# A change to a kernel

A Trainium2 kernel in raw Bass. Each change is traced through the code before it is run; then its result is given, and at the end why.

## The inputs

From the reference program:

~~~python
kernel_name = 'mk_seq_postln_d1_jaxref_r8_6c5482'
~~~

The reference program's inputs, by name, type and shape:

~~~text
L0_attn_x: float32 [32, 256, 128]
L0_attn_W_attn: float32 [384, 128]
L0_attn_W_proj: float32 [128, 128]
L0_attn_lora_attn_A: float32 [128, 64]
L0_attn_lora_attn_B: float32 [64, 384]
L0_attn_lora_proj_A: float32 [128, 64]
L0_attn_lora_proj_B: float32 [64, 128]
L0_attn_bn_gamma: float32 [384]
L0_attn_bn_beta: float32 [384]
L0_ffn_router_ln_scale: float32 [128]
L0_ffn_router_ln_bias: float32 [128]
L0_ffn_router_w: float32 [8, 128]
L0_ffn_router_b: float32 [8]
L0_ffn_expert_ln_scale: float32 [8, 128]
L0_ffn_expert_ln_bias: float32 [8, 128]
L0_ffn_w1: float32 [8, 512, 128]
L0_ffn_b1: float32 [8, 512]
L0_ffn_w2: float32 [8, 128, 512]
L0_ffn_b2: float32 [8, 128]
~~~

## The kernel

This version passes the check below. Parts that the changes do not touch are left out, as marked.

~~~python
from contextlib import ExitStack
import concourse.bass as bass
from concourse import mybir
F32 = mybir.dt.float32
BF16 = mybir.dt.bfloat16
F16 = mybir.dt.float16
I32 = mybir.dt.int32
U32 = mybir.dt.uint32
ALU = mybir.AluOpType
ACT = mybir.ActivationFunctionType
AXX = mybir.AxisListType.X
P = 128
MASKED = -1e30
EPS_BN = 1e-5
EPS_POST = 1e-5
EPS_FFN = 1e-6
class Progress:
    def __init__(self, eng, sem):
        self.eng, self.sem, self.base, self.n = eng, sem, 0, 0
    def did(self, ins):
        ins.then_inc(self.sem, 1)
        self.n += 1
    def settle(self):
        self.eng.wait_ge(self.sem, self.base + self.n)
def wait(eng, sem, value):
    if isinstance(value, int) and value <= 0:
        return
    eng.wait_ge(sem, value)
def run_steps(eng, step, total, unroll, front, back, progress=None, per_step=0):
    loops = (total - front - back) // unroll
    for k in range(front):
        step(k, k % unroll, k // unroll, k)
    if loops:
        start = progress.n if progress else 0
        with eng.Fori(0, loops) as i:
            if progress:
                progress.base = eng.snap(i * (unroll * per_step))
            for j in range(front, front + unroll):
                step(eng.snap(i * unroll + j), j % unroll, eng.snap(i + j // unroll), None)
            if progress:
                assert progress.n - start == unroll * per_step, (progress.n - start, unroll * per_step)
        if progress:
            progress.base, progress.n = 0, start + loops * unroll * per_step
    for k in range(front + loops * unroll, total):
        step(k, k % unroll, k // unroll, k)
def build(nc, x, w_attn, w_proj, la_a, la_b, lp_a, lp_b, gamma, beta, r_ls, r_lb, r_w, r_b,
          e_ls, e_lb, w1, b1, w2, b2, out):
    NB, T, C = x.shape
    E, H, _ = w1.shape
    R = la_a.shape[1]
    HC = H // P
    NTOK = NB * T
    NT = NTOK // P
    TPB = T // P
    CAP = NTOK + P
    DUMMY = E * CAP
    NB0 = 22
    NG = 2 * E
    NTILE = 2 * NT + NG
# ... lines 60 to 62 left out
    queue = nc.dram_tensor("queue", [DUMMY + NG * P, P], F32, kind="Internal").ap()
    yrows = nc.dram_tensor("yrows", [NTILE * P, P], F32, kind="Internal").ap()
    with ExitStack() as ctx:
        def sb(name, shape, dt=F32):
            return ctx.enter_context(nc.sbuf_tensor(name, shape, dt))
        def sem(name):
            return ctx.enter_context(nc.semaphore(name))
        bank = [ctx.enter_context(nc.psum_tensor(f"bank{i}", [P, 512], F32)) for i in range(8)]
        xT = sb("xT", [P, NTOK])
        x_all = sb("x_all", [P, NT, P])
        w1T = sb("w1T", [P, E, H])
        w2T = sb("w2T", [P, E, HC, P])
# ... lines 75 to 81 left out
        def carver(region):
            used = [0]
            def carve(shape):
                n, at = 1, used[0]
                for d in shape[1:]:
                    n *= d
                used[0] += n
                assert used[0] <= region.shape[1]
                names = "abcd"[:len(shape) - 1]
                return region[:, at:at + n].rearrange(f"p ({' '.join(names)}) -> p {' '.join(names)}",
                                                      **dict(zip(names, shape[1:])))
            return carve
        late = carver(xT)
        ident = sb("ident", [P, P])
        ident_b = sb("ident_b", [P, P], BF16)
        mask_b = sb("mask_b", [P, P], BF16)
        before = sb("before", [P, P], F16)
        not_before = sb("not_before", [P, P], F16)
        ones_h = sb("ones_h", [P, P], F16)
        ones = sb("ones", [P, P])
        ones_b = sb("ones_b", [P, P], BF16)
        zeros = sb("zeros", [P, P])
        inv_c = sb("inv_c", [1, P])
# ... lines 105 to 107 left out
        s_const, s_par, s_go = sem("s_const"), sem("s_par"), sem("s_go")
        s_pe, s_dve, s_act, s_pool = sem("s_pe"), sem("s_dve"), sem("s_act"), sem("s_pool")
        CH, RING = 4, 4
        NCH = NT // CH
        xin = sb("xin", [P, RING, CH, 132])
        s_xin = [sem(f"s_xin{i}") for i in range(RING)]
        s_t1, s_cp1 = sem("s_t1"), sem("s_cp1")
        s_ev = [sem("s_ev_act"), sem("s_ev_dve")]
        x_chunks = x.rearrange("b t c -> (b t) c").rearrange("(n j p) c -> n p j c", j=CH, p=P)
        wa = sb("wa", [P, 3, P])
        wp = sb("wp", [P, P])
        aA, aB = sb("aA", [P, R]), sb("aB", [R, 3 * P])
        pA, pB = sb("pA", [P, R]), sb("pB", [R, P])
        gb = sb("gb", [P, 2, 3])
        rls, rlb = sb("rls", [P, 1]), sb("rlb", [P, 1])
        rwT, rb = sb("rwT", [P, E]), sb("rb", [1, E])
        aAT, pAT = sb("aAT", [R, P]), sb("pAT", [R, P])
        wm = sb("wm", [P, 3, P])
        wmT = sb("wmT", [P, 3 * P])
        wn = sb("wn", [P, 3, P])
        cov = sb("cov", [P, P + 1])
        mu_row, nmu_row = sb("mu_row", [1, P]), sb("nmu_row", [1, P])
        scr3 = sb("scr3", [P, 3, P])
        bn = sb("bn", [P, 5, 3])
        s_bnv, s_bnl, s_bnr, s_cv = [sem(n) for n in ("s_bnv", "s_bnl", "s_bnr", "s_cv")]
        wpmT = sb("wpmT", [P, P])
        wp2T = sb("wp2T", [P, P])
        tv_bc = sb("tv_bc", [P, P])
        MT = sb("MT", [P, P])
# ... lines 137 to 141 left out
        rl_bc = sb("rl_bc", [P, P])
        rl_d = sb("rl_d", [P, 1])
        RW = sb("RW", [P, E])
        w_rows = sb("w_rows", [P, 2 * E * H])
        w1n = w_rows[:, 0:E * H].rearrange("p (e k d) -> p e k d", e=E, k=HC)
        w2n = w_rows[:, E * H:2 * E * H].rearrange("p (e h) -> p e h", e=E)
        after_weights = carver(w_rows)
        b1r = sb("b1r", [E * HC, P])
        b1c = sb("b1c", [P, E * HC])
        ls_bc, ld_bc = sb("ls_bc", [P, E * P]), sb("ld_bc", [P, E * P])
        w1s = sb("w1s", [P, HC, P])
        w1k = sb("w1k", [P, HC])
        s_w = [sem("s_w0"), sem("s_w1")]
        s_b1, s_b1t, s_b1c, s_ls, s_ld, s_w1p, s_wt, s_wc = [sem(n) for n in (
            "s_b1", "s_b1t", "s_b1c", "s_ls", "s_ld", "s_w1p", "s_wt", "s_wc")]
        U = 4
# ... lines 158 to 205 left out
        XR = 4
# ... lines 207 to 227 left out
        N_PARAM = 12
        s_own_dve, s_own_pool = sem("s_own_dve"), sem("s_own_pool")
        def own_wait(eng, s_own):
            eng.sem_inc(s_own, 1)
        out_v = out.rearrange("b (j p) c -> b p j c", p=P)
        s_x1, s_b2 = sem("s_x1"), sem("s_b2")
        zero_col = sb("zero_col", [P, 1])
        def x_row(b, t):
            return x_all[:, bass.ds(b * TPB + t, 1), :].rearrange("p a c -> p (a c)")
        block = ctx.enter_context(nc.Block())
        @block.sync
        def _(sp):
            def load_chunk(c, slot):
                sp.dma_start(xin[:, slot, :, 0:P], x_chunks[c]).then_inc(s_xin[slot], 16)
            def load_expert(e, slot, use):
                wait(sp, s_w[slot], use * 32)
                sp.dma_start(w1n[:, bass.ds(e, 1)].rearrange("p a k d -> p (a k) d"),
                             w1[e].rearrange("(k p) d -> p k d", p=P)).then_inc(s_w[slot], 16)
                sp.dma_start(w2n[:, bass.ds(e, 1)].rearrange("p a h -> p (a h)"), w2[e]).then_inc(s_w[slot], 16)
            for c in range(RING):
                load_chunk(c, c)
            sp.dma_start(b1r[:], b1.rearrange("e (k p) -> (e k) p", p=P)).then_inc(s_b1, 16)
            sp.dma_start(ls_bc[:], e_ls.rearrange("e d -> (e d)").partition_broadcast(P)).then_inc(s_ls, 16)
            sp.dma_start(ld_bc[:], e_lb.rearrange("e d -> (e d)").partition_broadcast(P)).then_inc(s_ls, 16)
            for e in range(2):
                load_expert(e, e, 0)
            with nc.allow_non_contiguous_dma(reason="small parameters, transposed"):
                for dst, src in ((wa[:], w_attn.rearrange("(i a) c -> i a c", a=3)), (wp[:], w_proj),
                                 (aA[:], la_a), (aB[:], la_b), (pA[:], lp_a), (pB[:], lp_b),
                                 (gb[:, 0, :], gamma.rearrange("(a p) -> p a", p=P)),
                                 (gb[:, 1, :], beta.rearrange("(a p) -> p a", p=P)),
                                 (rls[:], r_ls.unsqueeze(1)), (rlb[:], r_lb.unsqueeze(1)),
                                 (rb[:], r_b.unsqueeze(0)), (rwT[:], r_w.rearrange("e d -> d e"))):
                    sp.dma_start(dst, src).then_inc(s_par, 16)
            sp.dma_start(b2_bc[:], b2.rearrange("e d -> (e d)").partition_broadcast(P)).then_inc(s_go, 16)
            with sp.Fori(1, NCH // RING) as i:
                for j in range(RING):
                    sp.wait_ge(s_t1, i * RING + (j - RING + 1))
                    sp.wait_ge(s_cp1, i * RING + (j - RING + 1))
                    load_chunk(i * RING + j, j)
                    if j < 2:
                        load_expert(sp.snap(i * 2 + j), j, i)
            wait(sp, s_const, 1)
            sp.dma_start(queue[DUMMY:DUMMY + NG * P, :].rearrange("(a p) c -> p a c", p=P),
                         zeros[:, :].unsqueeze(1).to_broadcast([P, NG, P])).then_inc(s_zero, 16)
            sp.wait_ge(s_pad, 1)
            for e in range(E):
                end = sp.value_load(ends_i[0:1, e:e + 1], min_val=e * CAP, max_val=e * CAP + NTOK)
                sp.dma_start(queue[bass.ds(end, P), :], zeros[:]).then_inc(s_padd, 16)
            for q in range(U):
                sp.wait_ge(s_scat[q], 16 * 2 * TPB * (NB // U))
            sp.wait_ge(s_padd, 16 * E)
            sp.wait_ge(s_zero, 16)
            sp.wait_ge(s_tab, 1)
            def load_rows(j, slot):
                wait(sp, s_gt, j - XR + 1)
                row = sp.value_load(tab_row[0:1, bass.ds(j, 1)], min_val=0, max_val=DUMMY + (NG - 1) * P)
                sp.dma_start(xg[:, slot], queue[bass.ds(row, P), :]).then_inc(s_xg[slot], 16)
            run_steps(sp, lambda k, slot, use, known: load_rows(k, slot), NTILE, XR, XR, 0)
            with sp.Fori(0, NB) as b:
                sp.wait_ge(s_os, b + 1)
                sp.dma_start(out_v[b], x_all[:, bass.ds(b * TPB, TPB), :]).then_inc(s_out, 16)
            sp.wait_ge(s_out, 16 * NB)
        @block.gpsimd
        def _(pool):
# ... lines 293 to 345 left out
            pool.sem_inc(s_b2, 1)
            def scatter_step(b, q, use, known):
                wait(pool, s_pos, b + 1)
                own_wait(pool, s_own_pool)
                for t in range(TPB):
                    for c in range(2):
                        pool.indirect_dma_start(
                            out=queue, out_offset=bass.IndirectOffsetOnAxis(pos_i[:, q, t, c:c + 1], 0),
                            in_=xh[:, q, t, :], in_offset=None).then_inc(s_scat[q], 16)
            run_steps(pool, scatter_step, NB, U, 0, 0)
            def gather_step(b, r, n_tiles):
                wait(pool, s_comb, b - U + 1)
                pool.tensor_copy(yidx[:, r], ypos[:, bass.ds(b * TPB, TPB), :]).then_inc(s_yi, 1)
                wait(pool, s_yi, b + 1)
                own_wait(pool, s_own_pool)
                for t in range(TPB):
                    for c in range(2):
                        pool.indirect_dma_start(
                            out=gy[:, r, t, c, :], out_offset=None, in_=yrows[0:n_tiles * P, :],
                            in_offset=bass.IndirectOffsetOnAxis(yidx[:, r, t, c:c + 1], 0)).then_inc(s_gy[r], 16)
# ... lines 366 to 372 left out
        s_fold_pe, s_fold_dve = sem("s_fold_pe"), sem("s_fold_dve")
        @block.tensor
        def _(pe):
            mm, tr = pe.matmul, pe.transpose
            pe.wait_ge(s_const, 1)
            gram = bank[7][:, 0:P + 1]
            def gram_zero(start):
                return mm(gram, zeros[:], xin[:, 0, 0, 0:P + 1], start=start, stop=not start)
            pe.wait_ge(s_xin[0], 16)
            gram_zero(True)
            def chunk_step(k, q, use, known):
                pe.wait_ge(s_xin[q], use * 16 + 16)
                wait(pe, s_ev[q % 2], use * 2 + q // 2)
                for t in range(CH):
                    tr(bank[q % 2][:, t * P:(t + 1) * P], xin[:, q, t, 0:P], ident[:])
                for t in range(CH):
                    last = mm(gram, xin[:, q, t, 0:P], xin[:, q, t, 0:P + 1], start=False, stop=False)
                last.then_inc(s_t1, 1)
                if known == 0:
                    pe.wait_ge(s_b1, 16)
                    tr(bank[6][:, 0:E * HC], b1r[:], ident[0:E * HC, 0:E * HC]).then_inc(s_b1t, 1)
            run_steps(pe, chunk_step, NCH, RING, RING, 0)
            gram_zero(False)
            groups = iter(range(2 * E))
            def transpose_weights(n):
                for g in [next(groups) for _ in range(n)]:
                    e, which = g // 2, g % 2
                    if which == 0:
                        pe.wait_ge(s_w1p, e + 1)
                        pe.wait_ge(s_w[e % 2], 32 * (e // 2 + 1))
                    wait(pe, s_wc, g - 2)
                    for h in range(HC):
                        last = tr(bank[4 + g % 3][:, h * P:(h + 1) * P],
                                  w1n[:, e, h, :] if which == 0 else w2n[:, e, h * P:(h + 1) * P], ident[:])
                    last.then_inc(s_wt, 1)
            def round_opens(r):
                wait(pe, s_fold_dve, r)
            pe.wait_ge(s_par, 16 * N_PARAM)
            for h in range(2):
                pe.wait_ge(s_ev[h], NCH // 2)
            tr(bank[0][0:R, 0:P], aA[:], ident[:])
            tr(bank[0][0:R, P:2 * P], pA[:], ident[:]).then_inc(s_fold_pe, 1)
            transpose_weights(1)
            round_opens(1)
            mm(bank[1][:, 0:3 * P], aAT[:], aB[:], start=True, stop=True)
            mm(bank[2][:, 0:P], wp[:], ident[:], start=True, stop=False)
            mm(bank[2][:, 0:P], pB[:], pAT[:], start=False, stop=True)
            mm(bank[3][0:1, 0:P], cov[:, P:P + 1], ident[:], start=True, stop=True).then_inc(s_fold_pe, 1)
            transpose_weights(2)
            round_opens(2)
            for a in range(3):
                tr(bank[0][:, a * P:(a + 1) * P], wm[:, a, :], ident[:])
            mm(bank[3][:, P:2 * P], nmu_row[:], mu_row[:], start=True, stop=True)
            mm(bank[2][:, P:2 * P], wp[:], wpmT[:], start=True, stop=True).then_inc(s_fold_pe, 1)
            transpose_weights(1)
            round_opens(3)
            for g in range(3):
                tr(bank[0][:, g * P:(g + 1) * P], wmT[:, g * P:(g + 1) * P], ident[:])
            for g in range(3):
                last = mm(bank[1][:, g * (P + 1):(g + 1) * (P + 1)], wmT[:, g * P:(g + 1) * P], cov[:],
                          start=True, stop=True)
            last.then_inc(s_fold_pe, 1)
            transpose_weights(8)
            round_opens(4)
            mm(bank[2][:, 0:P], wn[:, 0, :], wn[:, 1, :], start=True, stop=True)
            mm(bank[2][:, P:P + 1], wn[:, 1, :], bn[:, 2, 0:1], start=True, stop=True)
            mm(bank[3][:, 0:P], wn[:, 2, :], wp2T[:], start=True, stop=True)
            mm(bank[3][:, P:2 * P], tv_bc[:], wp2T[:], start=True, stop=True)
            mm(bank[3][:, 2 * P:2 * P + E], rl_bc[:], rwT[:], start=True, stop=False)
            mm(bank[3][:, 2 * P:2 * P + E], inv_c[:], rb[:], start=False, stop=True).then_inc(s_fold_pe, 1)
            transpose_weights(4)
            round_opens(5)
            pe.wait_ge(s_wc, 2 * E)
            tally = bank[7][:, 0:TPB * E]
            logits = bank[5][:, T:T + TPB * E]
            def add(t, weights, m, **kw):
                return mm(bank[7][:, t * E:(t + 1) * E], weights[:], m, skip_group_check=True, **kw)
            mm(tally, ones_h[:], base_h[:].rearrange("p t e -> p (t e)"), start=True, stop=False,
               skip_group_check=True)
            def rank_rest(s):
                for t in range(TPB):
                    add(t, not_before, m_sum[:, s, t, :], start=False, stop=False)
                return add(0, ones_h, m_sum[:, s, 1, :], start=False, stop=False)
            def z_and_v(b, s, q):
                pe.wait_ge(s_xts, b + 1)
                wait(pe, s_zs, b)
                mm(bank[0][:, 0:T], MT[:], xTs[:, s, :], start=True, stop=True).then_inc(s_z, 1)
                if isinstance(b, int) and b == 0:
                    pe.wait_ge(s_cv, 1)
                wait(pe, s_vs, b)
                for t in range(TPB):
                    o = bank[1][:, t * P:(t + 1) * P]
                    mm(o, ones_b[:], cv3[:], start=True, stop=False)
                    last = mm(o, xTs[:, s, t * P:(t + 1) * P], wvvT[:], start=False, stop=True)
                last.then_inc(s_v, 1)
            def scores(b, s):
                pe.wait_ge(s_zs, b + 1)
                wait(pe, s_p, b - 1)
                sc = bank[2 + s]
                mm(sc[:, 0:P], ident_b[:], mask_b[:], start=True, stop=False)
                mm(sc[:, 0:P], zT[:, s, 0:P], xTs[:, s, 0:P], start=False, stop=True)
                mm(sc[:, P:2 * P], zT[:, s, P:T], xTs[:, s, 0:P], start=True, stop=True)
                mm(sc[:, 2 * P:3 * P], ident_b[:], mask_b[:], start=True, stop=False)
                mm(sc[:, 2 * P:3 * P], zT[:, s, P:T], xTs[:, s, P:T], start=False, stop=True).then_inc(s_sc, 1)
            def attend_step(k, q, use, known):
                has = {d: known is None or 0 <= known - d < NB for d in (-1, 1, 3, 4)}
# ... lines 479 to 481 left out
                if has[1]:
# ... lines 483 to 539 left out
            def ffn_step(k, q, use, known):
                if known is None or known >= 2:
                    e = pe.value_load(tab_e[0:1, bass.ds(k - 2, 1)], min_val=0, max_val=E - 1)
                if known is None or known < NTILE:
                    pe.wait_ge(s_xg[q], use * 16 + 16)
                    wait(pe, s_gts, k - 1)
                    tr(bank[q % 2][:, 0:P], xg[:, q, :], ident[:]).then_inc(s_gt, 1)
                if known is None or 0 <= known - 1 < NTILE:
                    j, s = k - 1, (q - 1) % 2
# ... lines 549 to 568 left out
        def _(act):
            def cp(out_, in_, bias=0.0):
                return act.activation(out_, in_, ACT.Identity, bias=bias)
            act.preload_act_table_set("natural_log_exp_and_others")
            act.wait_ge(s_const, 1)
            with act.Fori(0, NCH // 2) as i:
                act.wait_ge(s_t1, i * 2 + 1)
                cp(xT[:, bass.ds(i * (2 * CH * P), CH * P)], bank[0][:]).then_inc(s_ev[0], 1)
            for g in range(2 * E):
                act.wait_ge(s_wt, g + 1)
                dst = w2T[:, g // 2].rearrange("p h d -> p (h d)") if g % 2 else w1T[:, g // 2, :]
                cp(dst, bank[4 + g % 3][:], bias=zero_col[:]).then_inc(s_wc, 1)
                if g == 3:
                    act.wait_ge(s_bnv, 1)
                    act.activation(bn[:, 3, :], bn[:, 0, :], ACT.Ln, bias=eps_bn[:]).then_inc(s_bnl, 1)
                    act.wait_ge(s_bnl, 1)
                    act.activation(bn[:, 1, :], bn[:, 3, :], ACT.Exp, scale=-0.5).then_inc(s_bnr, 1)
            for h in range(2):
                act.wait_ge(s_ev[h], NCH // 2)
            act.wait_ge(s_fold_dve, 5)
            def copy_xT(b, s):
                wait(act, s_sc, b - 1)
                cp(xTs[:, s, :], xT[:, bass.ds(b * T, T)]).then_inc(s_xts, 1)
            def copy_z_v(b, q):
                act.wait_ge(s_z, b + 1)
                wait(act, s_sc, b - 1)
                cp(zT[:, q % 2, :], bank[0][:, 0:T], bias=u_z[:]).then_inc(s_zs, 1)
                act.wait_ge(s_v, b + 1)
                wait(act, s_y, b - U + 1)
                cp(vs[:, q % U].rearrange("p t c -> p (t c)"), bank[1][:, 0:T]).then_inc(s_vs, 1)
            def attend_step(k, q, use, known):
                has = {d: known is None or 0 <= known - d < NB for d in (-2, -1, 0, 1, 2, 3)}
                if known == 0:
# ... lines 602 to 604 left out
                if has[0]:
# ... lines 606 to 611 left out
                    act.activation(pr[:, s, 1:3, :].rearrange("p t c -> p (t c)"), bank[2 + s][:, P:3 * P], ACT.Exp,
                                   bias=nmax[:, s, 1:2], accum_out=rsum[:, q % U, 1:2]).then_inc(s_p, 1)
                if has[1]:
                    b, s = k - 1, (q - 1) % 2
                    act.wait_ge(s_pt, b + 1)
                    wait(act, s_y, b - 1)
                    cp(prT[:, s].rearrange("p t c -> p (t c)"), bank[4][:, 0:3 * P]).then_inc(s_pts, 1)
                if has[-1]:
                    copy_z_v(k + 1, q + 1)
                if has[3]:
                    b, s = k - 3, (q - 3) % 2
                    act.wait_ge(s_xht, b + 1)
                    wait(act, s_lg, b - 1)
                    cp(xhT[:, s].rearrange("p t c -> p (t c)"), bank[6][:, 0:T], bias=one_col[:]).then_inc(s_xhts, 1)
                if has[-2]:
                    copy_xT(k + 2, q % 2)
# ... lines 628 to 639 left out
            run_steps(act, attend_step, NB + 3, U, 5, 3)
            act.wait_ge(s_gd, 1)
            act.activation(gates[:, :, 1], gd[:], ACT.Exp).then_inc(s_ge, 1)
            def ffn_step(k, q, use, known):
                if known is None or known < NTILE:
                    act.wait_ge(s_gt, k + 1)
                    wait(act, s_h, k - 1)
                    cp(xgT[:, q % 2, :], bank[q % 2][:, 0:P], bias=one_col[:]).then_inc(s_gts, 1)
                if known is None or known >= 3:
                    j, slot = k - 3, (q - 3) % XR
                    act.wait_ge(s_yy, j + 1)
                    wait(act, s_yo[slot], (use if q == 3 else use - 1) * 16)
                    cp(ysb[:, slot, :], bank[4 + (q - 3) % 2][:, 0:P], bias=zero_col[:]).then_inc(s_ys, 1)
                if known is None or 0 <= known - 1 < NTILE:
                    j, s = k - 1, (q - 1) % 2
# ... lines 655 to 662 left out
            act.preload_act_table_set("natural_log_exp_and_others")
            def rsqrt_act(out_, ln_, neg_var, done):
                act.activation(ln_, neg_var, ACT.Ln, bias=eps_col[:], scale=-1.0).then_inc(s_ln7, 1)
                act.wait_ge(s_ln7, done + 1)
                act.activation(out_, ln_, ACT.Exp, scale=-0.5).then_inc(s_r7, 1)
            def norm(b, t, scale, shift):
                return act.activation(x_row(b, t), x_row(b, t), ACT.Identity, bias=shift, scale=scale)
# ... lines 670 to 672 left out
            with act.Fori(0, NB0) as b:
# ... lines 674 to 676 left out
                last.then_inc(s_os, 1)
            def norm_step(n, s, use, known):
                b = n + NB0
                mine = neg_mv[:, bass.ds(b * TPB, TPB), :]
# ... lines 681 to 693 left out
        def _(v):
            pg = Progress(v, s_dve)
            def op(ins):
                pg.did(ins)
            v.wait_ge(s_const, 1)
            def copy_chunk(c):
                v.wait_ge(s_t1, c * 2 + 2)
                v.tensor_copy(xT[:, bass.ds(c * (2 * CH * P) + CH * P, CH * P)], bank[1][:]).then_inc(s_ev[1], 1)
            def fold_expert(e, q, use):
                def of_expert(bc):
                    return bc[:, bass.ds(e * P, P)].unsqueeze(1).to_broadcast([P, HC, P])
                w = w1n[:, bass.ds(e, 1)].rearrange("p a k d -> p (a k) d")
                v.wait_ge(s_w[q], use * 32 + 32)
                op(v.tensor_tensor(w1s[:], w, of_expert(ld_bc), ALU.mult))
                op(v.tensor_tensor(w, w, of_expert(ls_bc), ALU.mult))
                pg.settle()
                op(v.tensor_reduce(w1k[:], w1s[:], AXX, ALU.add))
                pg.settle()
                op(v.scalar_tensor_tensor(out=w1k[:], in0=w1k[:], scalar=1.0 / C, in1=b1c[:, bass.ds(e * HC, HC)],
                                          op0=ALU.mult, op1=ALU.add))
                pg.settle()
                v.tensor_tensor(w, w, w1k[:].unsqueeze(2).to_broadcast([P, HC, P]), ALU.add).then_inc(s_w1p, 1)
            def chunk_and_expert(c, q, use, known):
                copy_chunk(c)
                if known == 0:
                    v.wait_ge(s_b1t, 1)
                    v.tensor_scalar(b1c[:], bank[6][:, 0:E * HC], 1.0 / C, None, ALU.mult).then_inc(s_b1c, 1)
                    v.wait_ge(s_ls, 32)
                    v.tensor_tensor(ld_bc[:], ld_bc[:], ls_bc[:], ALU.subtract).then_inc(s_ld, 1)
                    v.wait_ge(s_b1c, 1)
                    v.wait_ge(s_ld, 1)
                else:
                    fold_expert(c - 1, (q - 1) % 2, use if q == 1 else use - 1)
            run_steps(v, chunk_and_expert, NCH // 2, 2, 2, 0, progress=pg, per_step=4)
            fold_expert(E - 1, 1, E // 2 - 1)
            v.wait_ge(s_fold_pe, 1)
            v.wait_ge(s_par, 16 * N_PARAM)
            op(v.tensor_copy(aAT[:], bank[0][0:R, 0:P]))
            op(v.tensor_copy(pAT[:], bank[0][0:R, P:2 * P]))
# ... lines 733 to 735 left out
            v.wait_ge(s_fold_pe, 2)
            op(v.tensor_tensor(wm[:].rearrange("p a c -> p (a c)"), bank[1][:, 0:3 * P],
                               wa[:].rearrange("p a c -> p (a c)"), ALU.add))
            op(v.tensor_copy(wpmT[:], bank[2][:, 0:P]))
            op(v.tensor_copy(mu_row[:], bank[3][0:1, 0:P]))
            op(v.tensor_scalar(nmu_row[:], bank[3][0:1, 0:P], -1.0, None, ALU.mult))
            pg.settle()
            v.sem_inc(s_fold_dve, 1)
            v.wait_ge(s_fold_pe, 3)
            op(v.tensor_copy(wmT[:].rearrange("c (i a) -> c a i", a=3),
                             bank[0][:, 0:3 * P].rearrange("c (a i) -> c a i", a=3)))
            op(v.tensor_tensor(cov[:, 0:P], bank[3][:, P:2 * P], cov[:, 0:P], ALU.add))
            op(v.tensor_copy(wp2T[:], bank[2][:, P:2 * P]))
            pg.settle()
            v.sem_inc(s_fold_dve, 1)
            v.wait_ge(s_fold_pe, 4)
            pj = bank[1][:, 0:3 * (P + 1)].rearrange("p (g c) -> p g c", g=3)
            op(v.tensor_copy(wn[:].rearrange("p a c -> p (a c)"), bank[0][:, 0:3 * P]))
            op(v.tensor_tensor(rl_d[:], rlb[:], rls[:], ALU.subtract))
            pg.settle()
            for g in range(3):
                op(v.tensor_tensor(scr3[:, g, :], pj[:, g, 0:P], wn[:, g, :], ALU.mult))
            op(v.tensor_scalar(rl_bc[:], ones[:], rl_d[:], 1.0 / C, ALU.mult, ALU.mult))
            pg.settle()
            op(v.tensor_reduce(bn[:, 0, :], scr3[:], AXX, ALU.add))
            pg.settle()
# ... lines 762 to 773 left out
            op(v.tensor_tensor(bn[:, 3, :], pj[:, :, P], bn[:, 1, :], ALU.mult))
# ... lines 775 to 784 left out
            v.wait_ge(s_fold_pe, 5)
# ... lines 786 to 800 left out
            v.sem_inc(s_cv, 1)
            v.wait_ge(s_cp1, NCH)
            lgb = bank[5][:, T:T + TPB * E].rearrange("p (t e) -> p t e", e=E)
            rkb = bank[7][:, 0:TPB * E].rearrange("p (t e) -> p t e", e=E)
            def attend_step(k, q, use, known):
                has = {d: known is None or 0 <= known - d < NB for d in (0, 1, 2, 3, 4, 5)}
                if known == NB + 1:
# ... lines 808 to 813 left out
                def one_hots(b):
                    return oh_all[:, bass.ds(b * TPB, TPB), :, :]
# ... lines 816 to 878 left out
            PER_STEP = 1 + 2 + 1 + 2 + 2 + 1 + 1 + 2 + 1
# ... lines 880 to 943 left out
            AHEAD = 2
            def fetch_w1(k, q):
                e = v.value_load(tab_e[0:1, bass.ds(k, 1)], min_val=0, max_val=E - 1)
                wait(v, s_h, k - XR + 1)
                v.tensor_copy(w1c[:, q % XR, :], w1T[:, bass.ds(e, 1), :].rearrange("p a h -> p (a h)")
                              ).then_inc(s_w1s, 1)
            for k in range(AHEAD):
                fetch_w1(k, k)
            def ffn_step(k, q, use, known):
                fetch_w1(k + AHEAD, q + AHEAD)
                if known in (1, 2, 3):
                    late_routing(known - 1)
                if known == 3:
                    v.sem_inc(s_ypos, 1)
# ... lines 958 to 973 left out
            def moments_half(b, half):
                for t in range(TPB):
                    if half == 0:
                        op(v.bn_stats(st7[:, t, :], x_row(b, t)))
                    else:
                        op(v.bn_aggr(mv7[:, t, :], st7[:, t, :]))
            def store_moments(b):
                v.tensor_scalar(neg_mv[:, bass.ds(b * TPB, TPB), :], mv7[:], -1.0, None, ALU.mult).then_inc(s_mv, 1)
            v.wait_ge(s_x1, NB)
            def both_step(m, q, use, known):
                if known is None or known + K0 + AHEAD < NTILE:
                    fetch_w1(m + K0 + AHEAD, q + K0 + AHEAD)
                combine_half(use * U + q // 2, q // 2, use, q % 2, known is None or known >= 2,
                             known is None or known >= 4)
            BOTH = 2 * NB0
            run_steps(v, both_step, BOTH, 2 * U, 4 + (BOTH - 4 - 4) % (2 * U), 4, progress=pg, per_step=4)
            def tail_step(n, q, use, known):
                b, r = n + NB0, (q + NB0) % U
                b_use = use + NB0 // U + (q + NB0 % U) // U
                for half in range(2):
                    combine_half(b, r, b_use, half)
                if known == 1:
                    v.wait_ge(s_r7, 1)
                    v.tensor_tensor(sh70[:], neg_mv[:, 0:NB0 * TPB, 0], r70[:], ALU.mult).then_inc(s_sh70, 1)
            NB1 = NB - NB0
            TAIL_FRONT = U + NB1 % U
# ... lines 1000 to 1007 left out
NAMES = ("x", "W_attn", "W_proj", "lora_attn_A", "lora_attn_B", "lora_proj_A", "lora_proj_B", "bn_gamma", "bn_beta")
FFN_NAMES = ("router_ln_scale", "router_ln_bias", "router_w", "router_b", "expert_ln_scale", "expert_ln_bias",
             "w1", "b1", "w2", "b2")
def kernel(**inputs):
# ... lines 1012 to 1016 left out
    for name in ["L0_attn_" + n for n in NAMES] + ["L0_ffn_" + n for n in FFN_NAMES]:
        a = np.ascontiguousarray(inputs[name])
        arrays[name] = a
        args.append(nc.dram_tensor(name, a.shape, mybir.dt.from_np(a.dtype), kind="ExternalInput").ap())
    shape = inputs["L0_attn_x"].shape
    out = nc.dram_tensor("out", shape, F32, kind="ExternalOutput").ap()
# ... lines 1023 to 1026 left out
~~~

## The check

Each version is built for the chip and then run in the instruction-level simulator with its race detector on. The run must end, and the outputs must be finite and agree with the reference within bounds. A version can fail by a data race, a semaphore race, a deadlock, NaN or inf, wrong values, a read of memory that it has not written, or a refusal by the build. The simulator fills memory that was never written with NaN and refuses most reads of bytes that still belong to an earlier tile.

## Change 1, to the kernel above

~~~diff
--- before.py
+++ after.py
@@ -112,7 +112,7 @@
         xin = sb("xin", [P, RING, CH, 132])
         s_xin = [sem(f"s_xin{i}") for i in range(RING)]
         s_t1, s_cp1 = sem("s_t1"), sem("s_cp1")
-        s_ev = [sem("s_ev_act"), sem("s_ev_dve")]
+        s_ev = sem("s_ev")
         x_chunks = x.rearrange("b t c -> (b t) c").rearrange("(n j p) c -> n p j c", j=CH, p=P)
         wa = sb("wa", [P, 3, P])
         wp = sb("wp", [P, P])
@@ -126,7 +126,6 @@
         wmT = sb("wmT", [P, 3 * P])
         wn = sb("wn", [P, 3, P])
         cov = sb("cov", [P, P + 1])
-        mu_row, nmu_row = sb("mu_row", [1, P]), sb("nmu_row", [1, P])
         scr3 = sb("scr3", [P, 3, P])
         bn = sb("bn", [P, 5, 3])
         s_bnv, s_bnl, s_bnr, s_cv = [sem(n) for n in ("s_bnv", "s_bnl", "s_bnr", "s_cv")]
@@ -143,9 +142,13 @@
         rl_d = sb("rl_d", [P, 1])
         RW = sb("RW", [P, E])
         w_rows = sb("w_rows", [P, 2 * E * H])
-        w1n = w_rows[:, 0:E * H].rearrange("p (e k d) -> p e k d", e=E, k=HC)
-        w2n = w_rows[:, E * H:2 * E * H].rearrange("p (e h) -> p e h", e=E)
-        after_weights = carver(w_rows)
+        w2n = w_rows[:, 0:E * H].rearrange("p (e h) -> p e h", e=E)
+        w1n = w_rows[:, E * H:2 * E * H].rearrange("p (e k d) -> p e k d", e=E, k=HC)
+        LATE_W = 3
+        EARLY = 2 * E - LATE_W
+        after_weights = carver(w_rows[:, 0:(2 * E - LATE_W) * H])
+        def weights_bank(g):
+            return bank[4 + g % 3 if g < EARLY else 6]
         b1r = sb("b1r", [E * HC, P])
         b1c = sb("b1c", [P, E * HC])
         ls_bc, ld_bc = sb("ls_bc", [P, E * P]), sb("ld_bc", [P, E * P])
@@ -246,19 +249,8 @@
                 sp.dma_start(w2n[:, bass.ds(e, 1)].rearrange("p a h -> p (a h)"), w2[e]).then_inc(s_w[slot], 16)
             for c in range(RING):
                 load_chunk(c, c)
-            sp.dma_start(b1r[:], b1.rearrange("e (k p) -> (e k) p", p=P)).then_inc(s_b1, 16)
-            sp.dma_start(ls_bc[:], e_ls.rearrange("e d -> (e d)").partition_broadcast(P)).then_inc(s_ls, 16)
-            sp.dma_start(ld_bc[:], e_lb.rearrange("e d -> (e d)").partition_broadcast(P)).then_inc(s_ls, 16)
             for e in range(2):
                 load_expert(e, e, 0)
-            with nc.allow_non_contiguous_dma(reason="small parameters, transposed"):
-                for dst, src in ((wa[:], w_attn.rearrange("(i a) c -> i a c", a=3)), (wp[:], w_proj),
-                                 (aA[:], la_a), (aB[:], la_b), (pA[:], lp_a), (pB[:], lp_b),
-                                 (gb[:, 0, :], gamma.rearrange("(a p) -> p a", p=P)),
-                                 (gb[:, 1, :], beta.rearrange("(a p) -> p a", p=P)),
-                                 (rls[:], r_ls.unsqueeze(1)), (rlb[:], r_lb.unsqueeze(1)),
-                                 (rb[:], r_b.unsqueeze(0)), (rwT[:], r_w.rearrange("e d -> d e"))):
-                    sp.dma_start(dst, src).then_inc(s_par, 16)
             sp.dma_start(b2_bc[:], b2.rearrange("e d -> (e d)").partition_broadcast(P)).then_inc(s_go, 16)
             with sp.Fori(1, NCH // RING) as i:
                 for j in range(RING):
@@ -370,6 +362,7 @@
                     pool.wait_ge(s_ypos, 1)
                 run_steps(pool, lambda n, q, use, known: gather_step(n + first, (q + first) % U, n_tiles),
                           last - first, U, U if first == 0 else 0, 0)
+        s_gram = sem("s_gram")
         s_fold_pe, s_fold_dve = sem("s_fold_pe"), sem("s_fold_dve")
         @block.tensor
         def _(pe):
@@ -380,9 +373,41 @@
                 return mm(gram, zeros[:], xin[:, 0, 0, 0:P + 1], start=start, stop=not start)
             pe.wait_ge(s_xin[0], 16)
             gram_zero(True)
+            def round_opens(r):
+                wait(pe, s_fold_dve, r if r < 4 else r + 1)
+            def fold_round(r):
+                round_opens(r)
+                if r == 0:
+                    pe.wait_ge(s_par, 16 * N_PARAM)
+                    tr(bank[5][0:R, 0:P], aA[:], ident[:])
+                    last = tr(bank[5][0:R, P:2 * P], pA[:], ident[:])
+                elif r == 1:
+                    mm(bank[3][:, 0:3 * P], aAT[:], aB[:], start=True, stop=True)
+                    mm(bank[2][:, 0:P], wp[:], ident[:], start=True, stop=False)
+                    last = mm(bank[2][:, 0:P], pB[:], pAT[:], start=False, stop=True)
+                elif r == 2:
+                    for a in range(3):
+                        tr(bank[4][:, a * P:(a + 1) * P], wm[:, a, :], ident[:])
+                    last = mm(bank[2][:, P:2 * P], wp[:], wpmT[:], start=True, stop=True)
+                elif r == 3:
+                    for g in range(3):
+                        last = tr(bank[5][:, g * P:(g + 1) * P], wmT[:, g * P:(g + 1) * P], ident[:])
+                elif r == 4:
+                    for g in range(3):
+                        last = mm(bank[3][:, g * (P + 1):(g + 1) * (P + 1)], wmT[:, g * P:(g + 1) * P], cov[:],
+                                  start=True, stop=True)
+                else:
+                    mm(bank[2][:, 0:P], wn[:, 0, :], wn[:, 1, :], start=True, stop=True)
+                    mm(bank[2][:, P:P + 1], wn[:, 1, :], bn[:, 2, 0:1], start=True, stop=True)
+                    mm(bank[3][:, 0:P], wn[:, 2, :], wp2T[:], start=True, stop=True)
+                    mm(bank[3][:, P:2 * P], tv_bc[:], wp2T[:], start=True, stop=True)
+                    mm(bank[3][:, 2 * P:2 * P + E], rl_bc[:], rwT[:], start=True, stop=False)
+                    last = mm(bank[3][:, 2 * P:2 * P + E], inv_c[:], rb[:], start=False, stop=True)
+                last.then_inc(s_fold_pe, 1)
+            ROUND_AFTER_CHUNK = {1: 0, 4: 1, 6: 2, 7: 3}
             def chunk_step(k, q, use, known):
                 pe.wait_ge(s_xin[q], use * 16 + 16)
-                wait(pe, s_ev[q % 2], use * 2 + q // 2)
+                wait(pe, s_ev, k - 1)
                 for t in range(CH):
                     tr(bank[q % 2][:, t * P:(t + 1) * P], xin[:, q, t, 0:P], ident[:])
                 for t in range(CH):
@@ -391,58 +416,29 @@
                 if known == 0:
                     pe.wait_ge(s_b1, 16)
                     tr(bank[6][:, 0:E * HC], b1r[:], ident[0:E * HC, 0:E * HC]).then_inc(s_b1t, 1)
-            run_steps(pe, chunk_step, NCH, RING, RING, 0)
-            gram_zero(False)
-            groups = iter(range(2 * E))
-            def transpose_weights(n):
-                for g in [next(groups) for _ in range(n)]:
-                    e, which = g // 2, g % 2
-                    if which == 0:
-                        pe.wait_ge(s_w1p, e + 1)
-                        pe.wait_ge(s_w[e % 2], 32 * (e // 2 + 1))
-                    wait(pe, s_wc, g - 2)
+                if known in ROUND_AFTER_CHUNK:
+                    fold_round(ROUND_AFTER_CHUNK[known])
+            run_steps(pe, chunk_step, NCH, RING, 2 * RING, 0)
+            gram_zero(False).then_inc(s_gram, 1)
+            def transpose_weights(first, last):
+                for g in range(first, last):
+                    pe.wait_ge(s_w[g % 2], 32 * (g % E // 2 + 1))
+                    if g >= E:
+                        pe.wait_ge(s_w1p, g - E + 1)
+                    wait(pe, s_wc, g - 2 if g <= EARLY else g)
                     for h in range(HC):
-                        last = tr(bank[4 + g % 3][:, h * P:(h + 1) * P],
-                                  w1n[:, e, h, :] if which == 0 else w2n[:, e, h * P:(h + 1) * P], ident[:])
-                    last.then_inc(s_wt, 1)
-            def round_opens(r):
-                wait(pe, s_fold_dve, r)
-            pe.wait_ge(s_par, 16 * N_PARAM)
-            for h in range(2):
-                pe.wait_ge(s_ev[h], NCH // 2)
-            tr(bank[0][0:R, 0:P], aA[:], ident[:])
-            tr(bank[0][0:R, P:2 * P], pA[:], ident[:]).then_inc(s_fold_pe, 1)
-            transpose_weights(1)
-            round_opens(1)
-            mm(bank[1][:, 0:3 * P], aAT[:], aB[:], start=True, stop=True)
-            mm(bank[2][:, 0:P], wp[:], ident[:], start=True, stop=False)
-            mm(bank[2][:, 0:P], pB[:], pAT[:], start=False, stop=True)
-            mm(bank[3][0:1, 0:P], cov[:, P:P + 1], ident[:], start=True, stop=True).then_inc(s_fold_pe, 1)
-            transpose_weights(2)
-            round_opens(2)
-            for a in range(3):
-                tr(bank[0][:, a * P:(a + 1) * P], wm[:, a, :], ident[:])
-            mm(bank[3][:, P:2 * P], nmu_row[:], mu_row[:], start=True, stop=True)
-            mm(bank[2][:, P:2 * P], wp[:], wpmT[:], start=True, stop=True).then_inc(s_fold_pe, 1)
-            transpose_weights(1)
-            round_opens(3)
-            for g in range(3):
-                tr(bank[0][:, g * P:(g + 1) * P], wmT[:, g * P:(g + 1) * P], ident[:])
-            for g in range(3):
-                last = mm(bank[1][:, g * (P + 1):(g + 1) * (P + 1)], wmT[:, g * P:(g + 1) * P], cov[:],
-                          start=True, stop=True)
-            last.then_inc(s_fold_pe, 1)
-            transpose_weights(8)
-            round_opens(4)
-            mm(bank[2][:, 0:P], wn[:, 0, :], wn[:, 1, :], start=True, stop=True)
-            mm(bank[2][:, P:P + 1], wn[:, 1, :], bn[:, 2, 0:1], start=True, stop=True)
-            mm(bank[3][:, 0:P], wn[:, 2, :], wp2T[:], start=True, stop=True)
-            mm(bank[3][:, P:2 * P], tv_bc[:], wp2T[:], start=True, stop=True)
-            mm(bank[3][:, 2 * P:2 * P + E], rl_bc[:], rwT[:], start=True, stop=False)
-            mm(bank[3][:, 2 * P:2 * P + E], inv_c[:], rb[:], start=False, stop=True).then_inc(s_fold_pe, 1)
-            transpose_weights(4)
-            round_opens(5)
-            pe.wait_ge(s_wc, 2 * E)
+                        done = tr(weights_bank(g)[:, h * P:(h + 1) * P],
+                                  w2n[:, g, h * P:(h + 1) * P] if g < E else w1n[:, g - E, h, :], ident[:])
+                    done.then_inc(s_wt, 1)
+            pe.wait_ge(s_fold_dve, 4)
+            transpose_weights(0, 1)
+            fold_round(4)
+            transpose_weights(1, 7)
+            fold_round(5)
+            transpose_weights(7, EARLY)
+            pe.wait_ge(s_ev, NCH)
+            pe.wait_ge(s_wc, EARLY)
+            round_opens(6)
             tally = bank[7][:, 0:TPB * E]
             logits = bank[5][:, T:T + TPB * E]
             def add(t, weights, m, **kw):
@@ -479,6 +475,10 @@
                 if known == 0:
                     z_and_v(0, 0, 0)
                     scores(0, 0)
+                if known is not None and known < LATE_W:
+                    transpose_weights(EARLY + known, EARLY + known + 1)
+                if known == LATE_W:
+                    pe.wait_ge(s_wc, 2 * E)
                 if has[1]:
                     b, s = k - 1, (q - 1) % 2
                     pe.wait_ge(s_p, b + 1)
@@ -569,23 +569,35 @@
         def _(act):
             def cp(out_, in_, bias=0.0):
                 return act.activation(out_, in_, ACT.Identity, bias=bias)
+            act.dma_start(b1r[:], b1.rearrange("e (k p) -> (e k) p", p=P)).then_inc(s_b1, 16)
+            act.dma_start(ls_bc[:], e_ls.rearrange("e d -> (e d)").partition_broadcast(P)).then_inc(s_ls, 16)
+            act.dma_start(ld_bc[:], e_lb.rearrange("e d -> (e d)").partition_broadcast(P)).then_inc(s_ls, 16)
+            with nc.allow_non_contiguous_dma(reason="small parameters, transposed"):
+                for dst, src in ((wa[:], w_attn.rearrange("(i a) c -> i a c", a=3)), (wp[:], w_proj),
+                                 (aA[:], la_a), (aB[:], la_b), (pA[:], lp_a), (pB[:], lp_b),
+                                 (gb[:, 0, :], gamma.rearrange("(a p) -> p a", p=P)),
+                                 (gb[:, 1, :], beta.rearrange("(a p) -> p a", p=P)),
+                                 (rls[:], r_ls.unsqueeze(1)), (rlb[:], r_lb.unsqueeze(1)),
+                                 (rb[:], r_b.unsqueeze(0)), (rwT[:], r_w.rearrange("e d -> d e"))):
+                    act.dma_start(dst, src).then_inc(s_par, 16)
             act.preload_act_table_set("natural_log_exp_and_others")
             act.wait_ge(s_const, 1)
-            with act.Fori(0, NCH // 2) as i:
-                act.wait_ge(s_t1, i * 2 + 1)
-                cp(xT[:, bass.ds(i * (2 * CH * P), CH * P)], bank[0][:]).then_inc(s_ev[0], 1)
-            for g in range(2 * E):
+            def copy_chunk(c, q, use, known):
+                act.wait_ge(s_t1, c + 1)
+                cp(xT[:, bass.ds(c * (CH * P), CH * P)], bank[q][:]).then_inc(s_ev, 1)
+            run_steps(act, copy_chunk, NCH, 2, 0, 0)
+            def copy_weights(g):
                 act.wait_ge(s_wt, g + 1)
-                dst = w2T[:, g // 2].rearrange("p h d -> p (h d)") if g % 2 else w1T[:, g // 2, :]
-                cp(dst, bank[4 + g % 3][:], bias=zero_col[:]).then_inc(s_wc, 1)
-                if g == 3:
+                dst = w2T[:, g].rearrange("p h d -> p (h d)") if g < E else w1T[:, g - E, :]
+                cp(dst, weights_bank(g)[:], bias=zero_col[:]).then_inc(s_wc, 1)
+            for g in range(EARLY):
+                copy_weights(g)
+                if g == 2:
                     act.wait_ge(s_bnv, 1)
                     act.activation(bn[:, 3, :], bn[:, 0, :], ACT.Ln, bias=eps_bn[:]).then_inc(s_bnl, 1)
                     act.wait_ge(s_bnl, 1)
                     act.activation(bn[:, 1, :], bn[:, 3, :], ACT.Exp, scale=-0.5).then_inc(s_bnr, 1)
-            for h in range(2):
-                act.wait_ge(s_ev[h], NCH // 2)
-            act.wait_ge(s_fold_dve, 5)
+            act.wait_ge(s_fold_dve, 7)
             def copy_xT(b, s):
                 wait(act, s_sc, b - 1)
                 cp(xTs[:, s, :], xT[:, bass.ds(b * T, T)]).then_inc(s_xts, 1)
@@ -637,6 +649,8 @@
                     act.wait_ge(s_ln, b + 1)
                     act.activation(rr_all[:, bass.ds(b, 1), :, :].rearrange("p a n t -> p (a n) t"), lnv[:, s], ACT.Exp,
                                    scale=-0.5).then_inc(s_rr, 1)
+                if known is not None and known < LATE_W:
+                    copy_weights(EARLY + known)
             run_steps(act, attend_step, NB + 3, U, 5, 3)
             act.wait_ge(s_gd, 1)
             act.activation(gates[:, :, 1], gd[:], ACT.Exp).then_inc(s_ge, 1)
@@ -696,9 +710,6 @@
             def op(ins):
                 pg.did(ins)
             v.wait_ge(s_const, 1)
-            def copy_chunk(c):
-                v.wait_ge(s_t1, c * 2 + 2)
-                v.tensor_copy(xT[:, bass.ds(c * (2 * CH * P) + CH * P, CH * P)], bank[1][:]).then_inc(s_ev[1], 1)
             def fold_expert(e, q, use):
                 def of_expert(bc):
                     return bc[:, bass.ds(e * P, P)].unsqueeze(1).to_broadcast([P, HC, P])
@@ -713,51 +724,50 @@
                                           op0=ALU.mult, op1=ALU.add))
                 pg.settle()
                 v.tensor_tensor(w, w, w1k[:].unsqueeze(2).to_broadcast([P, HC, P]), ALU.add).then_inc(s_w1p, 1)
-            def chunk_and_expert(c, q, use, known):
-                copy_chunk(c)
-                if known == 0:
-                    v.wait_ge(s_b1t, 1)
-                    v.tensor_scalar(b1c[:], bank[6][:, 0:E * HC], 1.0 / C, None, ALU.mult).then_inc(s_b1c, 1)
-                    v.wait_ge(s_ls, 32)
-                    v.tensor_tensor(ld_bc[:], ld_bc[:], ls_bc[:], ALU.subtract).then_inc(s_ld, 1)
-                    v.wait_ge(s_b1c, 1)
-                    v.wait_ge(s_ld, 1)
+            def fold_round(r):
+                v.wait_ge(s_fold_pe, r + 1)
+                if r == 0:
+                    op(v.tensor_copy(aAT[:], bank[5][0:R, 0:P]))
+                    op(v.tensor_copy(pAT[:], bank[5][0:R, P:2 * P]))
+                elif r == 1:
+                    op(v.tensor_tensor(wm[:].rearrange("p a c -> p (a c)"), bank[3][:, 0:3 * P],
+                                       wa[:].rearrange("p a c -> p (a c)"), ALU.add))
+                    op(v.tensor_copy(wpmT[:], bank[2][:, 0:P]))
+                elif r == 2:
+                    op(v.tensor_copy(wmT[:].rearrange("c (i a) -> c a i", a=3),
+                                     bank[4][:, 0:3 * P].rearrange("c (a i) -> c a i", a=3)))
+                    op(v.tensor_copy(wp2T[:], bank[2][:, P:2 * P]))
                 else:
-                    fold_expert(c - 1, (q - 1) % 2, use if q == 1 else use - 1)
-            run_steps(v, chunk_and_expert, NCH // 2, 2, 2, 0, progress=pg, per_step=4)
-            fold_expert(E - 1, 1, E // 2 - 1)
-            v.wait_ge(s_fold_pe, 1)
-            v.wait_ge(s_par, 16 * N_PARAM)
-            op(v.tensor_copy(aAT[:], bank[0][0:R, 0:P]))
-            op(v.tensor_copy(pAT[:], bank[0][0:R, P:2 * P]))
+                    op(v.tensor_copy(wn[:].rearrange("p a c -> p (a c)"), bank[5][:, 0:3 * P]))
+                    op(v.tensor_tensor(rl_d[:], rlb[:], rls[:], ALU.subtract))
+                    pg.settle()
+                    op(v.tensor_scalar(rl_bc[:], ones[:], rl_d[:], 1.0 / C, ALU.mult, ALU.mult))
+                pg.settle()
+                v.sem_inc(s_fold_dve, 1)
+            v.wait_ge(s_b1t, 1)
+            op(v.tensor_scalar(b1c[:], bank[6][:, 0:E * HC], 1.0 / C, None, ALU.mult))
+            v.wait_ge(s_ls, 32)
+            op(v.tensor_tensor(ld_bc[:], ld_bc[:], ls_bc[:], ALU.subtract))
+            pg.settle()
+            def expert_step(e, q, use, known):
+                if known is not None:
+                    fold_round(known)
+                fold_expert(e, q, use)
+            run_steps(v, expert_step, E, 2, 4, 0, progress=pg, per_step=4)
+            v.wait_ge(s_gram, 1)
             op(v.tensor_scalar(cov[:], bank[7][:, 0:P + 1], 1.0 / NTOK, None, ALU.mult))
             pg.settle()
             v.sem_inc(s_fold_dve, 1)
-            v.wait_ge(s_fold_pe, 2)
-            op(v.tensor_tensor(wm[:].rearrange("p a c -> p (a c)"), bank[1][:, 0:3 * P],
-                               wa[:].rearrange("p a c -> p (a c)"), ALU.add))
-            op(v.tensor_copy(wpmT[:], bank[2][:, 0:P]))
-            op(v.tensor_copy(mu_row[:], bank[3][0:1, 0:P]))
-            op(v.tensor_scalar(nmu_row[:], bank[3][0:1, 0:P], -1.0, None, ALU.mult))
-            pg.settle()
-            v.sem_inc(s_fold_dve, 1)
-            v.wait_ge(s_fold_pe, 3)
-            op(v.tensor_copy(wmT[:].rearrange("c (i a) -> c a i", a=3),
-                             bank[0][:, 0:3 * P].rearrange("c (a i) -> c a i", a=3)))
-            op(v.tensor_tensor(cov[:, 0:P], bank[3][:, P:2 * P], cov[:, 0:P], ALU.add))
-            op(v.tensor_copy(wp2T[:], bank[2][:, P:2 * P]))
-            pg.settle()
-            v.sem_inc(s_fold_dve, 1)
-            v.wait_ge(s_fold_pe, 4)
-            pj = bank[1][:, 0:3 * (P + 1)].rearrange("p (g c) -> p g c", g=3)
-            op(v.tensor_copy(wn[:].rearrange("p a c -> p (a c)"), bank[0][:, 0:3 * P]))
-            op(v.tensor_tensor(rl_d[:], rlb[:], rls[:], ALU.subtract))
-            pg.settle()
+            v.wait_ge(s_fold_pe, 5)
+            pj = bank[3][:, 0:3 * (P + 1)].rearrange("p (g c) -> p g c", g=3)
             for g in range(3):
                 op(v.tensor_tensor(scr3[:, g, :], pj[:, g, 0:P], wn[:, g, :], ALU.mult))
-            op(v.tensor_scalar(rl_bc[:], ones[:], rl_d[:], 1.0 / C, ALU.mult, ALU.mult))
+            op(v.tensor_copy(bn[:, 2, :], pj[:, :, P]))
             pg.settle()
             op(v.tensor_reduce(bn[:, 0, :], scr3[:], AXX, ALU.add))
+            op(v.tensor_tensor(bn[:, 4, :], bn[:, 2, :], bn[:, 2, :], ALU.mult))
+            pg.settle()
+            op(v.tensor_tensor(bn[:, 0, :], bn[:, 0, :], bn[:, 4, :], ALU.subtract))
             pg.settle()
             v.sem_inc(s_bnv, 1)
             op(v.tensor_scalar(bn[:, 4, :], bn[:, 0, :], -0.5, -0.5 * EPS_BN, ALU.mult, ALU.add))
@@ -771,7 +781,7 @@
             pg.settle()
             op(v.tensor_tensor(bn[:, 1, :], bn[:, 1, :], gb[:, 0, :], ALU.mult))
             pg.settle()
-            op(v.tensor_tensor(bn[:, 3, :], pj[:, :, P], bn[:, 1, :], ALU.mult))
+            op(v.tensor_tensor(bn[:, 3, :], bn[:, 2, :], bn[:, 1, :], ALU.mult))
             pg.settle()
             op(v.tensor_tensor(bn[:, 2, :], gb[:, 1, :], bn[:, 3, :], ALU.subtract))
             pg.settle()
@@ -782,7 +792,7 @@
             op(v.tensor_scalar(tv_bc[:], ones[:], bn[:, 2, 2:3], None, ALU.mult))
             pg.settle()
             v.sem_inc(s_fold_dve, 1)
-            v.wait_ge(s_fold_pe, 5)
+            v.wait_ge(s_fold_pe, 6)
             op(v.tensor_copy(MT[:], bank[2][:, 0:P]))
             op(v.tensor_copy(u_z[:], bank[2][:, P:P + 1]))
             op(v.tensor_copy(wvvT[:], bank[3][:, 0:P]))
~~~

### Trace

1. The hunks, in order.
- `s_ev` becomes one semaphore.
- `mu_row`/`nmu_row` are removed.
- `w_rows` is relaid: `w2n` first, `w1n` second. `after_weights` is limited to `(2 * E - LATE_W) * H` columns. `weights_bank(g)` is new.
- The SP loads of `b1r`, `ls_bc`, `ld_bc` and the twelve parameters move to ACT.
- `s_gram` is new.
- PE `fold_round` 0..5 runs on banks 2 to 5, four rounds of it between chunks. PE front becomes `2 * RING`.
- Weight transposes are reordered, three of them inside `attend_step`.
- ACT copies every chunk, then 13 weight groups, then 3 late ones, and waits for `s_fold_dve` 7.
- DVE folds rounds between experts, and variance becomes second moment minus squared mean (`bn` rows 0, 2, 4).

2. Sizes. The old transpose calls total 1+2+1+8+4 = 16 = 2E, so E = 8. Expert loads 2 + 2(NCH/4 - 1) = 8 give NCH = 16. `x` chunks of 4 tiles give NTOK = 8192. T = 256, NB = 32, H = 512, HC = 4, EARLY = 13.

3. Is a chunk bank overwritten too soon? Chunk k writes `bank[k%2]`, last read by the copy of chunk k-2, which makes `s_ev` k-1. PE has `wait(pe, s_ev, k - 1)`: chunks 0 and 1 skip, chunk 2 waits 1, chunk 9 waits 8, chunk 15 waits 14. ACT runs 8 trips of two, `c = i*2+j`, bank `j`, waiting `s_t1 >= c+1`, and only ACT increments `s_ev`. The PE loop starts at 8 with 2 trips of 4, and `use = i + j//4` starts at 2, so `s_xin` waits 48. Closed.

4. Does ACT read its own `xT` without the removed `s_ev` waits? `copy_xT(0)` reads columns 0..255, written by chunk 0. PE waited for `s_ev >= 1` at chunk 2, and ACT later waits on PE's `s_wt`. Chunks 14 and 15 hold columns from 7168, first read at b = 28, when ACT waits `s_sc >= 27`. Those scores follow `pe.wait_ge(s_ev, NCH)`. The same wait protects banks 0 and 1 for `z_and_v`. Closed.

5. Fold counts. DVE increments `s_fold_dve` in rounds 0..3 (1..4), after `cov` (5), after `tv_bc` (6), and at the old final increment (7). The old total of 5 agrees with the new 7: four rounds replace two increments. PE rounds 1, 2, 3 open at 1, 2, 3; round 4 at 5, round 5 at 6, `round_opens(6)` at 7. PE makes `s_fold_pe` 1..6; DVE waits 1..4, 5, 6. All agree.

6. Can the interleaving deadlock? PE round 0 follows chunk 1 and needs only `s_par`, loaded by ACT before any ACT wait. Round 1 follows chunk 4, whose slot SP refills after `s_t1 >= 1` and `s_cp1 >= 1`. DVE needs expert 0 before round 1 and expert 1 before round 2; both are loaded up front. Expert 2 is needed before DVE round 3 and is issued by SP straight after chunk 4. PE round 3 opens on DVE round 2's increment, made before `fold_expert(2)`. DVE's last experts need SP's i = 3 trip, and PE chunks 8..15 do not wait for DVE. The producers of `s_cp1` are left out and unchanged in the diff. No cycle appears.

7. DVE lost `v.wait_ge(s_par, ...)`, yet reads `wa`, `rlb`, `rls` and `gb`. PE waits `s_par` 192 before round 0's transposes, and DVE first waits `s_fold_pe >= 1`, which the last of those transposes raises. Ordered transitively. `b1c` follows `s_b1t`, `ld_bc` follows `s_ls` 32, and both are settled before use.

8. Bank reuse in rounds. Bank 5 is read by DVE round 0 and rewritten in round 3 (opens at 3). Bank 3 is read in round 1 and rewritten in round 4 (opens at 5), then in round 5 after 6, past the `pj` reads. Bank 2 is rewritten in round 2 after `wpmT` is settled. Bank 4 from round 2 and bank 5 from round 3 are free at `pe.wait_ge(s_fold_dve, 4)`, before group 0. Bank 6's `b1c` read precedes that too. The gram group stays open in bank 7 while rounds start groups elsewhere; the Trainium skill's PSUM page limits a `first_mm` clear to its own bank and quadrants, so the gram keeps its bits. DVE reads it after `s_gram`, which `gram_zero(False)` raises behind all gram matmuls.

9. Weight groups. Group g < 13 uses bank 4+g%3 and waits `s_wc >= g-2`, the copy of g-3. Group 13 goes to bank 6, last used by group 11, and its own wait is only 11. Is that short? `pe.wait_ge(s_wc, EARLY)` came earlier with 13, so yes in itself but covered. Groups 14 and 15 wait 14 and 15, and step 3 waits 16. `s_w[g % 2]` with `g % E // 2 + 1` picks the right expert slot, since E is even; group 15 waits 128. `s_w1p >= g-E+1` covers the fold.

10. Deadlock of late groups? ACT copies group 13 at the end of its step 0, after `copy_z_v(1)` and `copy_xT(2)`. PE issues group 13 in step 0 without needing that copy, then goes on to batch 1. PE step 1 waits 14, available after ACT step 0. ACT step 1 waits `s_pt`, served by PE step 1 after group 14. The pattern repeats to step 3. `xhT` is read from bank 6 by ACT from k = 3; PE's producer lines are left out, but its printed `has` set includes 3 and the wait for 16 comes first.

11. Overlap in `w_rows`. Late groups are `w1n` experts 5..7, columns 4096+2560 = 6656 to 8191. The carver ends at 13*512 = 6656. It meets exactly, with no overlap. Before ACT's first attention write, `s_wt >= 13` shows PE finished every earlier group. Whether the carved tiles fit 6656 columns is asserted by the carver; those lines are left out.

12. ACT at g == 2 waits `s_bnv`. DVE needs `s_fold_pe` 5, which PE gives after group 0 alone. PE group 6 waits `s_wc >= 4`, so it blocks until the ACT `Ln`/`Exp` pair ends; DVE does not need group 6 for `s_bnv`. Then round 5 runs after 6. No cycle.

13. Arithmetic. `pj[:, g, 0:P]` times `wn` summed is w'E[xx']w, and column P is w'mu. Row 0 minus row 2 squared is the old variance. Settles separate each dependent pair, including the subtract before `s_bnv`. `bn[:, 2]` must survive to `bn[:, 3] = bn[:, 2] * bn[:, 1]`; the refinement lines between are partly left out, and a scratch use of row 2 there would spoil it. The printed ones use rows 4, 0, 1 and 3. PSUM inputs number one per instruction.

14. Loop accounting on DVE: front 4, two trips of two experts, four `op` calls each, 8 = `unroll * per_step`. `use = i + j//2` begins at 2, so `s_w` waits 96. The assertion holds.

15. Weighing. No printed line yields a fault. The riskiest new access is group 13 writing bank 6 with its short own wait, closed by `pe.wait_ge(s_wc, EARLY)`; next is carved storage against late weights, closed by the 6656 boundary. Residual doubt sits in unseen carve sizes and row 2 of `bn`. The forecast is a pass.

Verdict before the run: it passes the check (chance of passing: 84 in 100).

### Result

The version passed the check.

## Why change 1 passed

A near version read memory that it had not written, or went out of bounds:

~~~text
RuntimeError: Attempt to read data for sbuf tensor cov (id: 47) accessed memory that's uninitialized
~~~

From that version to this one:

~~~diff
--- before.py
+++ after.py
@@ -375,5 +375,5 @@
             gram_zero(True)
             def round_opens(r):
-                wait(pe, s_fold_dve, r)
+                wait(pe, s_fold_dve, r if r < 4 else r + 1)
             def fold_round(r):
                 round_opens(r)
@@ -598,5 +598,5 @@
                     act.wait_ge(s_bnl, 1)
                     act.activation(bn[:, 1, :], bn[:, 3, :], ACT.Exp, scale=-0.5).then_inc(s_bnr, 1)
-            act.wait_ge(s_fold_dve, 6)
+            act.wait_ge(s_fold_dve, 7)
             def copy_xT(b, s):
                 wait(act, s_sc, b - 1)
~~~

The easiest place to break is the renumbering of `s_fold_dve`. DVE now raises it in rounds 0 to 3 (values 1 to 4), after `cov` (5), after `tv_bc` (6), and once more after the final copies such as `MT` (7). Rounds 1 to 3 consume only the preceding DVE round. PE `fold_round(4)` streams `cov[:]` as an operand, so it needs the fifth increment.

`wait(pe, s_fold_dve, r if r < 4 else r + 1)` makes rounds 4, 5 and 6 open at 5, 6 and 7.

In the near version `round_opens(4)` waited for 4. `pe.wait_ge(s_fold_dve, 4)` had already met that value, so nothing held PE until `cov` was written. DVE still had the fold of expert 3, the folds of experts 4 to 7 and the `cov` write ahead of it. The message names the tensor `cov` as uninitialized. The message names no instruction, but the only printed reader of `cov` after the change is the `mm(..., wmT[...], cov[:], ...)` of round 4. The same off-by-one would have let round 5 open before `tv_bc` was ready (not run separately).

The deciding rule comes from the code: where nothing else already orders its operand's write ahead of the read, a wait must count every increment up to the one that follows that write. The message confirms what happens when it does not.

On a chip. No chip run of this version is shown, and a pass in the simulator leaves that open.

The trace in hindsight. The forecast was right. Step 5 decided it: it lists "after `cov` (5)" and "round 4 at 5", which is the exact wait the near version had wrong, though step 15 ranked group 13 on bank 6 as the riskiest access instead. Recounted: 1+2+1+8+4 = 16, 4096 + 5*512 = 6656 = 13*512, group 6 waits 4, and group 13 waits 11 under an earlier 13. Steps 6, 10, 11 and 13 rested partly on left-out lines: `s_cp1` producers, the bank 6 producer, the carved sizes, and any use of `bn` row 2. The pass settles those doubts for the simulated run.

To carry over. When a change inserts increments into a counting semaphore shared by numbered rounds, list each increment with the buffer it publishes and check that every round's wait reaches the increment behind its last-written operand.
